# Rescheduling of the shared expert's head groups: where their last stages run at the end of the attention phase, and which steps of the shared phase finish and store the 16 head tiles

A Trainium2 kernel in raw Bass, reviewed for correctness before it was run.

## The reference

~~~python
import numpy as np
import jax
import jax.numpy as jnp
def _softmax(x, axis=-1):
    return jax.nn.softmax(x, axis=axis)
def _gelu(x):
    return jax.nn.gelu(x, approximate=True)
def _silu(x):
    return jax.nn.silu(x)
def _sigmoid(x):
    return jax.nn.sigmoid(x)
def _layernorm(x, axis=-1, eps=1e-05):
    m = jnp.mean(x, axis=axis, keepdims=True)
    v = jnp.var(x, axis=axis, keepdims=True)
    return (x - m) / jnp.sqrt(v + eps)
def _scatter_add(tgt, idx, src, axis=0):
    return tgt.at[idx].add(src)
def _segment_sum(src, seg, n):
    return jax.ops.segment_sum(src, seg, n)
kernel_name = 'mk_lm_tower_d1_tok_ids512_r4_189e75'
def setup_inputs(seed: int=0):
    np.random.seed(seed)
    _w = jnp.asarray
    def _rec_inputs():
        import jax
        import jax.numpy as jnp
        _rk = jax.random.key(seed)
        x = jax.random.randint(jax.random.fold_in(_rk, 1), (128, 128), 0, 12500, jnp.int32)
        return x
    x = _rec_inputs()
    def _L0_tok_setup():
        import jax, jax.numpy as jnp
        import numpy as np
        VOCAB = 12500
        DIM = 128
        NUM_NUM = 250
        key = jax.random.key(seed)
        k1, k2 = jax.random.split(key)
        x = jax.random.randint(k1, (8, 1024), 0, VOCAB, dtype=jnp.int32)
        weight = jax.random.normal(k2, (VOCAB, DIM), dtype=jnp.float32) * 0.1
        ids = jnp.arange(VOCAB)
        is_num = ids < NUM_NUM
        num_value = jnp.where(is_num, ids, 0).astype(jnp.int32)
        return {'x': x, 'weight': weight, 'num_value': num_value, 'is_num': is_num}
    _L0_tok_all = _L0_tok_setup()
    _L0_tok_in = {k: v for k, v in _L0_tok_all.items() if k in ('weight', 'num_value', 'is_num')}
    del _L0_tok_all
    def _L0_attn_setup():
        import jax, jax.numpy as jnp
        import numpy as np
        B, N, DIM = (16, 256, 128)
        H, DH = (8, 64)
        MASK_VAL = -1e-09
        key = jax.random.key(seed)
        ks = jax.random.split(key, 8)
        w = 0.02
        x = jax.random.normal(ks[0], (B, N, DIM), dtype=jnp.float32)
        Wq = jax.random.normal(ks[1], (DIM, H * DH), dtype=jnp.float32) * w
        Wkv = jax.random.normal(ks[2], (DIM, 2 * H * DH), dtype=jnp.float32) * w
        scale = jnp.full((H,), DH ** (-0.5), dtype=jnp.float32)
        mix_pre = jax.random.normal(ks[3], (H, H), dtype=jnp.float32) * w
        mix_post = jax.random.normal(ks[4], (H, H), dtype=jnp.float32) * w
        Wout = jax.random.normal(ks[5], (H * DH, DIM), dtype=jnp.float32) * w
        bout = jnp.zeros((DIM,), dtype=jnp.float32)
        return {'x': x, 'Wq': Wq, 'Wkv': Wkv, 'scale': scale, 'mix_pre': mix_pre, 'mix_post': mix_post, 'Wout': Wout, 'bout': bout}
    _L0_attn_all = _L0_attn_setup()
    _L0_attn_in = {k: v for k, v in _L0_attn_all.items() if k in ('Wq', 'Wkv', 'scale', 'mix_pre', 'mix_post', 'Wout', 'bout')}
    del _L0_attn_all
    def _L0_ffn_setup():
        import math
        import jax, jax.numpy as jnp
        import numpy as np
        B, T, D, FF, E = (32, 256, 128, 512, 8)
        CAPACITY_FACTOR = 1.25
        CAP = int(math.ceil(CAPACITY_FACTOR * B * T / E))
        def _bank_residual(x2, Wr, br, W1, b1, W2, b2):
            N, d = x2.shape
            e = Wr.shape[1]
            logits = x2 @ Wr + br
            probs = jax.nn.softmax(logits, axis=-1)
            expert = jnp.argmax(probs, axis=-1)
            gate = jnp.take_along_axis(probs, expert[:, None], axis=-1)[:, 0]
            oneh = jax.nn.one_hot(expert, e, dtype=x2.dtype)
            pos = (jnp.cumsum(oneh, axis=0) * oneh).sum(-1).astype(jnp.int32) - 1
            keep = pos < CAP
            slot = expert.astype(jnp.int32) * CAP + jnp.minimum(pos, CAP - 1)
            xd = jnp.where(keep[:, None], x2, 0.0)
            buf = jnp.zeros((e * CAP, d), x2.dtype).at[slot].add(xd)
            buf = buf.reshape(e, CAP, d)
            h = jax.nn.gelu(jnp.einsum('ecd,edf->ecf', buf, W1) + b1[:, None, :], approximate=False)
            out = jnp.einsum('ecf,efd->ecd', h, W2) + b2[:, None, :]
            y = out.reshape(e * CAP, d)[slot]
            return y * (gate * keep.astype(x2.dtype))[:, None]
        key = jax.random.key(seed)
        ks = jax.random.split(key, 18)
        s = 0.02
        inp = {'x': jax.random.normal(ks[0], (B, T, D), dtype=jnp.float32), 'Wr_sp': jax.random.normal(ks[1], (D, E)) * s, 'br_sp': jnp.zeros((E,), jnp.float32), 'Wr_fq': jax.random.normal(ks[2], (D, E)) * s, 'br_fq': jnp.zeros((E,), jnp.float32), 'Ws1': jax.random.normal(ks[3], (D, FF)) * s, 'bs1': jnp.zeros((FF,), jnp.float32), 'Ws2': jax.random.normal(ks[4], (FF, D)) * s, 'bs2': jnp.zeros((D,), jnp.float32), 'W1_sp': jax.random.normal(ks[5], (E, D, FF)) * s, 'b1_sp': jnp.zeros((E, FF), jnp.float32), 'W2_sp': jax.random.normal(ks[6], (E, FF, D)) * s, 'b2_sp': jnp.zeros((E, D), jnp.float32), 'W1_fq': jax.random.normal(ks[7], (E, D, FF)) * s, 'b1_fq': jnp.zeros((E, FF), jnp.float32), 'W2_fq': jax.random.normal(ks[8], (E, FF, D)) * s, 'b2_fq': jnp.zeros((E, D), jnp.float32)}
        return inp
    _L0_ffn_all = _L0_ffn_setup()
    _L0_ffn_in = {k: v for k, v in _L0_ffn_all.items() if k in ('Wr_sp', 'br_sp', 'Wr_fq', 'br_fq', 'Ws1', 'bs1', 'Ws2', 'bs2', 'W1_sp', 'b1_sp', 'W2_sp', 'b2_sp', 'W1_fq', 'b1_fq', 'W2_fq', 'b2_fq')}
    del _L0_ffn_all
    return {'x': x, 'L0_tok_weight': _L0_tok_in['weight'], 'L0_tok_num_value': _L0_tok_in['num_value'], 'L0_tok_is_num': _L0_tok_in['is_num'], 'L0_attn_Wq': _L0_attn_in['Wq'], 'L0_attn_Wkv': _L0_attn_in['Wkv'], 'L0_attn_scale': _L0_attn_in['scale'], 'L0_attn_mix_pre': _L0_attn_in['mix_pre'], 'L0_attn_mix_post': _L0_attn_in['mix_post'], 'L0_attn_Wout': _L0_attn_in['Wout'], 'L0_attn_bout': _L0_attn_in['bout'], 'L0_ffn_Wr_sp': _L0_ffn_in['Wr_sp'], 'L0_ffn_br_sp': _L0_ffn_in['br_sp'], 'L0_ffn_Wr_fq': _L0_ffn_in['Wr_fq'], 'L0_ffn_br_fq': _L0_ffn_in['br_fq'], 'L0_ffn_Ws1': _L0_ffn_in['Ws1'], 'L0_ffn_bs1': _L0_ffn_in['bs1'], 'L0_ffn_Ws2': _L0_ffn_in['Ws2'], 'L0_ffn_bs2': _L0_ffn_in['bs2'], 'L0_ffn_W1_sp': _L0_ffn_in['W1_sp'], 'L0_ffn_b1_sp': _L0_ffn_in['b1_sp'], 'L0_ffn_W2_sp': _L0_ffn_in['W2_sp'], 'L0_ffn_b2_sp': _L0_ffn_in['b2_sp'], 'L0_ffn_W1_fq': _L0_ffn_in['W1_fq'], 'L0_ffn_b1_fq': _L0_ffn_in['b1_fq'], 'L0_ffn_W2_fq': _L0_ffn_in['W2_fq'], 'L0_ffn_b2_fq': _L0_ffn_in['b2_fq']}
def reference(x, L0_tok_weight, L0_tok_num_value, L0_tok_is_num, L0_attn_Wq, L0_attn_Wkv, L0_attn_scale, L0_attn_mix_pre, L0_attn_mix_post, L0_attn_Wout, L0_attn_bout, L0_ffn_Wr_sp, L0_ffn_br_sp, L0_ffn_Wr_fq, L0_ffn_br_fq, L0_ffn_Ws1, L0_ffn_bs1, L0_ffn_Ws2, L0_ffn_bs2, L0_ffn_W1_sp, L0_ffn_b1_sp, L0_ffn_W2_sp, L0_ffn_b2_sp, L0_ffn_W1_fq, L0_ffn_b1_fq, L0_ffn_W2_fq, L0_ffn_b2_fq):
    import jax
    import jax.numpy as jnp
    def _L0_tok_ref(x, weight, num_value, is_num):
        import jax, jax.numpy as jnp
        import numpy as np
        VOCAB = 12500
        DIM = 128
        NUM_NUM = 250
        dim = weight.shape[1]
        freqs = jnp.arange(1, dim + 1, dtype=jnp.float32)
        scaled = num_value.astype(jnp.float32) / 1000.0
        sin_table = jnp.sin(scaled[:, None] * freqs[None, :])
        table = jnp.where(is_num[:, None], sin_table, weight)
        return table[x]
    def _L0_attn_ref(x, Wq, Wkv, scale, mix_pre, mix_post, Wout, bout):
        import jax, jax.numpy as jnp
        import numpy as np
        B, N, DIM = (16, 256, 128)
        H, DH = (8, 64)
        MASK_VAL = -1e-09
        b, n, _ = x.shape
        q = (x @ Wq).reshape(b, n, H, DH).transpose(0, 2, 1, 3)
        kv = (x @ Wkv).reshape(b, n, 2, H, DH)
        k = kv[:, :, 0].transpose(0, 2, 1, 3)
        v = kv[:, :, 1].transpose(0, 2, 1, 3)
        dots = jnp.einsum('bhid,bhjd->bhij', q, k) * scale[None, :, None, None]
        eye = jnp.eye(n, dtype=bool)
        dots = jnp.where(eye, jnp.float32(MASK_VAL), dots)
        dots = jnp.einsum('bhij,hg->bgij', dots, mix_pre)
        attn = jax.nn.softmax(dots, axis=-1)
        attn = jnp.einsum('bhij,hg->bgij', attn, mix_post)
        out = jnp.einsum('bhij,bhjd->bhid', attn, v)
        out = out.transpose(0, 2, 1, 3).reshape(b, n, H * DH)
        return out @ Wout + bout
    def _L0_ffn_ref(x, Wr_sp, br_sp, Wr_fq, br_fq, Ws1, bs1, Ws2, bs2, W1_sp, b1_sp, W2_sp, b2_sp, W1_fq, b1_fq, W2_fq, b2_fq):
        import math
        import jax, jax.numpy as jnp
        import numpy as np
        B, T, D, FF, E = (32, 256, 128, 512, 8)
        CAPACITY_FACTOR = 1.25
        CAP = int(math.ceil(CAPACITY_FACTOR * B * T / E))
        def _bank_residual(x2, Wr, br, W1, b1, W2, b2):
            N, d = x2.shape
            e = Wr.shape[1]
            logits = x2 @ Wr + br
            probs = jax.nn.softmax(logits, axis=-1)
            expert = jnp.argmax(probs, axis=-1)
            gate = jnp.take_along_axis(probs, expert[:, None], axis=-1)[:, 0]
            oneh = jax.nn.one_hot(expert, e, dtype=x2.dtype)
            pos = (jnp.cumsum(oneh, axis=0) * oneh).sum(-1).astype(jnp.int32) - 1
            keep = pos < CAP
            slot = expert.astype(jnp.int32) * CAP + jnp.minimum(pos, CAP - 1)
            xd = jnp.where(keep[:, None], x2, 0.0)
            buf = jnp.zeros((e * CAP, d), x2.dtype).at[slot].add(xd)
            buf = buf.reshape(e, CAP, d)
            h = jax.nn.gelu(jnp.einsum('ecd,edf->ecf', buf, W1) + b1[:, None, :], approximate=False)
            out = jnp.einsum('ecf,efd->ecd', h, W2) + b2[:, None, :]
            y = out.reshape(e * CAP, d)[slot]
            return y * (gate * keep.astype(x2.dtype))[:, None]
        b, t, d = x.shape
        x2 = x.reshape(b * t, d)
        shared = jax.nn.gelu(x2 @ Ws1 + bs1, approximate=False) @ Ws2 + bs2
        y = shared
        y = y + _bank_residual(x2, Wr_sp, br_sp, W1_sp, b1_sp, W2_sp, b2_sp)
        y = y + _bank_residual(x2, Wr_fq, br_fq, W1_fq, b1_fq, W2_fq, b2_fq)
        return y.reshape(b, t, d)
    h = _L0_tok_ref(x, L0_tok_weight, L0_tok_num_value, L0_tok_is_num)
    h = h + _L0_attn_ref(_layernorm(h, axis=-1), L0_attn_Wq, L0_attn_Wkv, L0_attn_scale, L0_attn_mix_pre, L0_attn_mix_post, L0_attn_Wout, L0_attn_bout)
    h = h + _L0_ffn_ref(_layernorm(h, axis=-1), L0_ffn_Wr_sp, L0_ffn_br_sp, L0_ffn_Wr_fq, L0_ffn_br_fq, L0_ffn_Ws1, L0_ffn_bs1, L0_ffn_Ws2, L0_ffn_bs2, L0_ffn_W1_sp, L0_ffn_b1_sp, L0_ffn_W2_sp, L0_ffn_b2_sp, L0_ffn_W1_fq, L0_ffn_b1_fq, L0_ffn_W2_fq, L0_ffn_b2_fq)
    return h
_drawn_inputs = setup_inputs
def setup_inputs(seed=0):
    import zlib
    import numpy as np
    out = dict(_drawn_inputs(seed))
    spreads = {'L0_attn_scale': (0.125, 0.6),
     'L0_attn_bout': (0.0, 0.1),
     'L0_ffn_br_sp': (0.0, 0.283),
     'L0_ffn_br_fq': (0.0, 0.359),
     'L0_ffn_bs1': (0.0, 0.293),
     'L0_ffn_bs2': (0.0, 0.1),
     'L0_ffn_b1_sp': (0.0, 2.0),
     'L0_ffn_b2_sp': (0.0, 0.579),
     'L0_ffn_b1_fq': (0.0, 2.0),
     'L0_ffn_b2_fq': (0.0, 0.568)}
    factors = {'L0_attn_Wq': 8.0,
     'L0_attn_Wkv': 8.0,
     'L0_attn_mix_pre': 8.0,
     'L0_attn_mix_post': 6.934,
     'L0_attn_Wout': 7.85,
     'L0_ffn_W1_sp': 6.315,
     'L0_ffn_W1_fq': 6.499}
    for name, (base, spread) in spreads.items():
        noise = np.random.default_rng([zlib.crc32(name.encode()), seed]).standard_normal(out[name].shape)
        drawn = base * np.exp(spread * noise) if base else spread * noise
        out[name] = jnp.asarray(drawn.astype(out[name].dtype))
    for name, factor in factors.items():
        out[name] = (out[name] * factor).astype(out[name].dtype)
    return out
~~~

## The kernel before

This version passed the check below.

Parts that the change does not touch are left out, as marked.

~~~python
from contextlib import ExitStack
import concourse.bass as bass
from concourse import mybir
F32 = mybir.dt.float32
F32R = mybir.dt.float32r
BF16 = mybir.dt.bfloat16
I32 = mybir.dt.int32
U8 = mybir.dt.uint8
ALU = mybir.AluOpType
ACT = mybir.ActivationFunctionType
X_AXIS = mybir.AxisListType.X
P = 128
VOCAB, D = 12500, 128
B, N = 128, 128
TILES = B * N // P
H, DH = 8, 64
HD = H * DH
HC = HD // P
E, FF = 8, 512
FC = FF // P
CAP = 1280
ROWS = E * CAP
BANKS = 2
RE = BANKS * E
EPS = 1e-5
MASK_VAL = -1e-9
TWO_PI_HI = 6.28125
TWO_PI_LO = 0.0019353071795864769
INV_TWO_PI = 0.15915494309189535
ROUND = 12582912.0
PI_BELOW = 3.1415925
HEAD = 8
ZERO_ROWS = 10
FILLS = ROWS // P // ZERO_ROWS
DROPPED = 1 << 20
GROUP = 2 * P
EACH = CAP // GROUP
RING = EACH
BATCH = 8
LATE = TILES - 2 * BATCH
VP = 125
VR = VOCAB // VP
VC = 10
def need(eng, sem, count, most=None):
    if isinstance(count, int):
        if most is not None:
            count = min(count, most)
        if count <= 0:
            return
    eng.wait_ge(sem, count)
def need_apart(eng, sem, count):
    need(eng, sem, count)
    if not isinstance(count, int):
        eng.nop(nofuse=True)
class Chain:
# ... lines 56 to 60 left out
    def wait(self, apart=False):
        if self.at is None:
            self.eng.wait_ge(self.sem, self.n)
        else:
            i, first, per, before = self.at
            self.eng.wait_ge(self.sem, i * per + (self.n - first * per))
# ... lines 67 to 90 left out
def build(nc, x, weight, num_value, is_num, Wq, Wkv, scale, mix_pre, mix_post, Wout, bout,
          Wr_sp, br_sp, Wr_fq, br_fq, Ws1, bs1, Ws2, bs2,
          W1_sp, b1_sp, W2_sp, b2_sp, W1_fq, b1_fq, W2_fq, b2_fq, out):
    table = nc.dram_tensor("table", (VOCAB, D), F32).ap()
    sent = [nc.dram_tensor(f"sent_{b}", (ROWS, D), F32).ap() for b in ("sp", "fq")]
    answered = [nc.dram_tensor(f"answered_{b}", (ROWS, D), F32).ap() for b in ("sp", "fq")]
    with ExitStack() as whole:
        def keep(name, shape, dt=F32):
            return whole.enter_context(nc.sbuf_tensor(name, shape, dt))
# ... lines 100 to 109 left out
        first.loaded, first.s_hi, first.s_lo = (whole.enter_context(nc.semaphore(n)) for n in ("w_loaded", "w_hi", "w_lo"))
        with ExitStack() as s:
            zeros = s.enter_context(nc.sbuf_tensor("zeros", [P, ZERO_ROWS * D], F32))
            s_zeroed = s.enter_context(nc.semaphore("s_zeroed"))
            C = RouterConstants(lambda n, shape, dt=F32: s.enter_context(nc.sbuf_tensor(n, shape, dt)))
            mats = {n: s.enter_context(nc.sbuf_tensor(n, [P, H * D], F32R))
                    for n in ("M_hi", "M_lo", "N_hi", "N_lo")}
            masked = [s.enter_context(nc.sbuf_tensor(f"masked{k}", [P, H * N], F32)) for k in range(2)]
            off_diag = s.enter_context(nc.sbuf_tensor("off_diag", [P, N], I32))
# ... lines 119 to 124 left out
        s_in = [whole.enter_context(nc.semaphore(f"in{k}")) for k in range(RING)]
# ... lines 126 to 144 left out
def load_expert(sp, weights, e, slot, sem):
    W1, b1, W2, b2 = weights
    if len(W1.shape) == 3:
        W1, b1, W2, b2 = (t[bass.ds(e, 1)] for t in weights)
        src = (W1.rearrange("o d f -> (o d) f"), b1.rearrange("o (c p) -> p (o c)", p=P),
               W2.rearrange("o (c p) d -> p (o c) d", p=P), b2.to_broadcast([P, D]))
    else:
        src = (W1, b1.rearrange("(c p) -> p c", p=P), W2.rearrange("(c p) d -> p c d", p=P),
               b2.rearrange("(o d) -> o d", o=1).to_broadcast([P, D]))
# ... lines 154 to 159 left out
def setup(nc, x, weight, num_value, is_num, Wq, Wkv, scale, mix_pre, mix_post, Wout,
          bout, Wr_sp, br_sp, Wr_fq, br_fq, table, sent, ident, ids, mats, masked, off_diag, h_sb, zeros, C):
    CH = VC * D
    CHUNKS = VR // VC
    with ExitStack() as s:
        def sb(name, shape, dt=F32):
            return s.enter_context(nc.sbuf_tensor(name, shape, dt))
        def sem(name):
            return s.enter_context(nc.semaphore(name))
# ... lines 169 to 194 left out
        ps_t = [s.enter_context(nc.psum_tensor(f"ps_t{k}", [P, 512], F32)) for k in range(3)]
        ps_m = s.enter_context(nc.psum_tensor("ps_m", [P, H * D], F32))
        ps_n = s.enter_context(nc.psum_tensor("ps_n", [P, H * D], F32))
        ps_c = s.enter_context(nc.psum_tensor("ps_c", [P, 512], F32))
# ... lines 199 to 272 left out
        def _(act):
# ... lines 274 to 280 left out
            for c in range(CHUNKS):
# ... lines 282 to 292 left out
                if c in (HC + 1, CHUNKS - 1):
                    w = int(c == CHUNKS - 1)
                    act.wait_ge(s_M, w + 1)
                    nc.scalar.activation(mats["MN"[w] + "_hi"][:, :], (ps_m, ps_n)[w][:, :], ACT.Copy).then_inc(s_hi, 1)
# ... lines 297 to 360 left out
                    dve.wait_ge(s_coefd, 1)
                    link.inc(nc.vector.tensor_copy(ids[:, :], ps_c[:, 256:384]))
                    link(nc.vector.tensor_copy(diag[:, :], ps_c[:, 128:128 + H]))
                    for k in range(2):
                        link.inc(nc.vector.tensor_copy(masked[k][:, :].rearrange("p (g j) -> p g j", g=H),
                                                       diag[:, :].unsqueeze(2).to_broadcast([P, H, N])))
            put_sines(CHUNKS - 1)
            dve.wait_ge(s_hi, 2)
            for ps, m in ((ps_m, "M"), (ps_n, "N")):
                link.inc(nc.vector.tensor_tensor(mats[m + "_lo"][:, :], ps[:, :], mats[m + "_hi"][:, :].bitcast(F32), ALU.subtract))
            dve.wait_ge(s_rank, 1)
            link(nc.vector.tensor_copy(C.rank[:, :], C.rank_i[:, :]))
def send(nc, sent, x2, to_row, t, b, sem):
    c = (t % BATCH) * BANKS + b
    nc.gpsimd.indirect_dma_start(
        sent[b], bass.IndirectOffsetOnAxis(ap=to_row[(t // BATCH) % 2][:, c:c + 1], axis=0),
        x2[t % 16][:, :], None, bounds_check=ROWS - 1, oob_is_err=False).then_inc(sem, 16)
def attention(nc, bank, shared, first, C, table, sent, ident, h_sb, ids, slots, gates, norm2,
              x2, to_row, mats, masked, off_diag, zeros, s_zeroed):
    BODY, FIRST, LAST, LEAD, END = 16, 2, 7, 12, TILES + 20
    GROUPS, QUADS = TILES // 2, TILES // 4
    LOGIT_COL, CUM_COL = D, D + BATCH * RE
    with ExitStack() as s:
        def sb(name, shape, dt=F32):
            return s.enter_context(nc.sbuf_tensor(name, shape, dt))
        def pb(name, cols):
            return s.enter_context(nc.psum_tensor(name, [P, cols], F32))
        def sem(name):
            return s.enter_context(nc.semaphore(name))
        chosen, carry, rank, mv1, mv2, var = C.chosen, C.carry, C.rank, C.mv1, C.mv2, C.var
        got = [sb(f"got{k}", [P, D]) for k in range(8)]
        gi = [sb(f"gi{k}", [P, 4], I32) for k in range(2)]
        x1 = [sb(f"x1_{k}", [P, 2 * D]) for k in range(2)]
        xT_hi = sb("xT_hi", [P, 4, 2 * N], F32R)
        xT_lo = sb("xT_lo", [P, 4, 2 * N], F32R)
        w_hi = [sb(f"w_hi{k}", [P, 2, H, N], F32R) for k in range(2)]
        w_lo = [sb(f"w_lo{k}", [P, 2, H, N], F32R) for k in range(2)]
        nmax = [sb(f"nmax{k}", [P, H]) for k in range(2)]
        expd = [sb(f"expd{k}", [P, H * N]) for k in range(2)]
        total = [sb(f"total{k}", [P, H]) for k in range(4)]
        rtotal = [sb(f"rtotal{k}", [P, H]) for k in range(2)]
        prob = [sb(f"prob{k}", [P, H * N]) for k in range(2)]
        probT = [sb(f"probT{k}", [P, H * N]) for k in range(2)]
        u = [sb(f"u{k}", [P, H * D]) for k in range(2)]
        x2T = sb("x2T", [P, 4 * N])
        stat = [sb(f"stat{k}", [P, 6]) for k in range(8)]
        rstd = [sb(f"rstd{k}", [P, 8]) for k in range(2)]
        logits = sb("logits", [P, BATCH * RE])
        work = sb("work", [P, BATCH * RE])
        work2 = sb("work2", [P, BATCH * RE])
        expo = sb("expo", [P, BATCH * RE])
        counts = sb("counts", [P, (BATCH + 1) * RE])
        top = sb("top", [P, BATCH * BANKS])
        gate = sb("gate", [P, BATCH * BANKS])
        key = sb("key", [P, BATCH * BANKS])
        place = sb("place", [P, BATCH * BANKS])
        slot = sb("slot", [P, BATCH * BANKS])
        over = sb("over", [P, BATCH * BANKS])
        ps_s = pb("ps_s", H * N)
        ps_ut = pb("ps_ut", H * D)
        ps_w = [pb(f"ps_w{k}", 512) for k in range(2)]
        ps_x = pb("ps_x", 512)
        ps_o = pb("ps_o", 512)
        ws1, ws2, bs1_c = sb("ws1", [P, FF]), sb("ws2", [P, FC, D]), sb("bs1_c", [P, FC])
        ws1_hi, ws1_lo = w_hi[0][:, 0, 0:FC, :], w_lo[0][:, 0, 0:FC, :]
        AFTER = {132: (0,), 133: (1,), 134: (2,), 135: (3,), 136: (4,), 137: (5,), 138: range(6, HEAD + 2)}
        names = ("head_w", "head_hi", "head_made", "head_turned", "head_xhi", "head_xlo", "head_up", "head_gelu",
                 "head_down", "head_out", "scored", "copied", "maxed", "expd", "rtot", "normed", "turned", "turn_out", "u_made", "u_out",
                 "pv", "h1", "w_made", "w_hi", "w_lo", "x_made", "x_turned", "xhi", "xlo", "stat1", "stat2",
                 "rstd", "x2", "x2_turned", "x2T", "logit", "logit_out", "chosen", "cum", "cum_out", "routed",
                 "gate_in", "gate_exp", "resid", "chain", "pchain")
        S = {n: sem("a_" + n) for n in names}
        s_got = [sem(f"a_got{k}") for k in range(8)]
        s_sent = [sem(f"a_sent{k}") for k in range(8)]
        block = s.enter_context(nc.Block())
        def live(i, k):
            return not isinstance(i, int) or 0 <= BODY * i + k < TILES
        def tile(i, k):
            return i * BODY + k
        def group(i, k):
            return i * (BODY // 2) + k // 2
        def head_stages(i, k):
            return AFTER.get(k, ()) if isinstance(i, int) else ()
        def hidden(t, f):
            return t[:, f * GROUP:(f + 1) * GROUP]
        def quad(i, k):
            return i * (BODY // 4) + k // 4
        def batch(i, k):
            return i * (BODY // BATCH) + k // BATCH
        def landed(i, k):
            return (i * (BODY // 8) + k // 8 + 1) * 16
        @block.sync
        def _(sp):
            load_expert(sp, bank, 0, first, first.loaded)
            W1, b1, W2, _ = shared
            for dst, src in ((ws1[:, :], W1), (ws2[:, :, :], W2.rearrange("(c p) d -> p c d", p=P)),
                             (bs1_c[:, :], b1.rearrange("(c p) -> p c", p=P))):
                sp.dma_start(dst, src, allow_slow_non_contiguous=True).then_inc(S["head_w"], 16)
            for b in range(BANKS):
                z_t = sent[b].rearrange("(p n r) d -> n p (r d)", p=P, r=ZERO_ROWS)
                for n in range(FILLS):
                    sp.wait_ge(S["scored"], b * FILLS + n + 1)
                    sp.dma_start(z_t[n], zeros[:, :]).then_inc(s_zeroed, 16)
        @block.gpsimd
        def _(pool):
            link = Chain(pool, S["pchain"])
            def step(i, k):
                j = k % 4
                if live(i, k - 2):
                    need(pool, S["rtot"], tile(i, k - 1))
                    need(pool, S["turned"], tile(i, k - 3))
                    nc.gpsimd.tensor_tensor(prob[k % 2][:, :].rearrange("p (g j) -> p g j", g=H),
                                            expd[k % 2][:, :].rearrange("p (g j) -> p g j", g=H),
                                            rtotal[k % 2][:, :].unsqueeze(2).to_broadcast([P, H, N]),
                                            ALU.mult).then_inc(S["normed"], 1)
                if live(i, k + 10):
                    if (k + 10) % 4 == 0:
                        q = quad(i, k + 10)
                        if (not isinstance(i, int)) or q >= 2:
                            for b in range(4):
                                pool.wait_ge(s_got[(k + 10 + b) % 8], landed(i, k + 2 + b))
                        link(nc.gpsimd.tensor_copy(gi[((k + 10) // 4) % 2][:, :], ids[:, bass.ds(tile(i, k + 10), 4)]))
                    need(pool, S["x_made"], group(i, k + 2) + 1)
                    need_apart(pool, S["resid"], tile(i, k + 3))
                    nc.gpsimd.indirect_dma_start(
                        got[(k + 10) % 8][:, :], None, table,
                        bass.IndirectOffsetOnAxis(ap=gi[((k + 10) // 4) % 2][:, (k + 10) % 4:(k + 10) % 4 + 1], axis=0),
                    ).then_inc(s_got[(k + 10) % 8], 16)
                if live(i, k + 7):
                    pool.wait_ge(s_got[(k + 7) % 8], landed(i, k + 7))
                    nc.gpsimd.tensor_tensor(h_sb[:, bass.ds(tile(i, k + 7) * D, D)], got[(k + 7) % 8][:, :],
                                            C.bout_b[:, :], ALU.add).then_inc(S["resid"], 1)
                if j == 0 and (live(i, k + 4) or live(i, k - 8)):
                    if live(i, k + 4):
                        need(pool, S["stat1"], quad(i, k + 4) + 1)
                    if live(i, k - 8):
                        need(pool, S["stat2"], quad(i, k - 8) + 1)
                    need(pool, S["x_made"], group(i, k), GROUPS)
                    need(pool, S["x2"], group(i, k - 12), GROUPS)
                    if not isinstance(i, int):
                        pool.nop(nofuse=True)
                    m1, m2 = mv1[(k // 4 + 1) % 2], mv2[(k // 4) % 2]
# ... lines 503 to 505 left out
                if live(i, k - 20):
                    t = k - 20
                    if isinstance(i, int) and t == 0:
                        pool.wait_ge(s_zeroed, 16 * BANKS * FILLS)
                    need_apart(pool, S["routed"], batch(i, t) + 1)
                    late = isinstance(i, int) and tile(i, t) >= LATE
                    for b in range(1 if late else BANKS):
                        send(nc, sent, x2, to_row, t, b, s_sent[t // 2 % 8])
            pipelined(pool, step, BODY, FIRST, LAST, LEAD, END, link, PCHAIN)
# ... lines 515 to 517 left out
        def _(pe):
            def step(i, k):
                j = k % 4
                if j == 0 and live(i, k - 12):
                    need(pe, S["x2T"], quad(i, k - 12) + 1)
                    need(pe, S["h1"], tile(i, k - 4), TILES)
# ... lines 524 to 526 left out
                    mm.then_inc(S["logit"], 1)
                if k % BATCH == 2 and live(i, k - 18):
                    need(pe, S["chosen"], batch(i, k - 18) + 1)
                    need(pe, S["h1"], tile(i, k - 4), TILES)
# ... lines 531 to 548 left out
                if live(i, k - 3):
# ... lines 550 to 553 left out
                    mm.then_inc(S["turned"], 1)
                if k % 2 and live(i, k + 3):
                    m = group(i, k + 3)
                    need(pe, S["x_made"], m + 1)
# ... lines 558 to 574 left out
                if live(i, k - 4):
                    need(pe, S["turn_out"], tile(i, k - 3))
                    need(pe, S["u_out"], tile(i, k - 3))
                    need(pe, S["h1"], tile(i, k - 4))
                    if j == 0 and live(i, k - 12):
                        need(pe, S["logit_out"], quad(i, k - 12) + 1)
                    if k % BATCH == 2 and live(i, k - 18):
                        need(pe, S["cum_out"], batch(i, k - 18) + 1)
                    for g in range(H):
# ... lines 584 to 586 left out
                if live(i, k - 3):
# ... lines 588 to 595 left out
                    mm.then_inc(S["u_made"], 1)
                if j == 2 and live(i, k - 10):
                    need(pe, S["x2"], group(i, k - 10) + 2)
                    need(pe, S["xlo"], group(i, k + 2) + 1, GROUPS)
                    for b in range(4):
                        mm = nc.tensor.transpose(ps_x[:, b * N:(b + 1) * N], x2[(k - 10 + b) % 16][:, :], ident[:, :])
                    mm.then_inc(S["x2_turned"], 1)
                for n in head_stages(i, k):
                    if n < HEAD:
                        pe.wait_ge(S["head_made"], n + 1)
                        need(pe, S["head_xlo"], n - 1)
# ... lines 607 to 610 left out
                        mm.then_inc(S["head_turned"], 1)
                    if 0 <= n - 1 < HEAD:
                        m = n - 1
                        pe.wait_ge(S["head_xlo"], m + 1)
# ... lines 615 to 621 left out
                        mm.then_inc(S["head_up"], 1)
                    if 0 <= n - 2 < HEAD:
                        m = n - 2
                        pe.wait_ge(S["head_gelu"], m + 1)
# ... lines 626 to 633 left out
        def _(act):
            def step(i, k):
# ... lines 636 to 643 left out
                if live(i, k - 4):
                    need(act, S["u_made"], tile(i, k - 3))
                    need(act, S["pv"], tile(i, k - 5))
                    nc.scalar.activation(u[k % 2][:, :], ps_ut[:, :], ACT.Copy).then_inc(S["u_out"], 1)
                if j == 3 and live(i, k - 11):
                    q = quad(i, k - 11)
                    need(act, S["x2_turned"], q + 1)
# ... lines 651 to 660 left out
                if live(i, 2 * (k // 2 + 1)):
                    m = k // 2 + 1
                    for q in (2 * (k % 2), 2 * (k % 2) + 1):
                        need(act, S["w_made"], group(i, 2 * m) * 4 + q + 1)
                        need(act, S["scored"], tile(i, 2 * m) - 2)
                        nc.scalar.activation(w_hi[m % 2][:, :, 2 * q:2 * q + 2, :].rearrange("p b g j -> p g b j"),
                                             ps_w[q % 2][:, :].rearrange("p (g b j) -> p g b j", g=2, b=2),
                                             ACT.Copy).then_inc(S["w_hi"], 1)
                if k % 2 and live(i, k + 3):
                    m = group(i, k + 3)
                    need(act, S["x_turned"], m + 1)
                    need(act, S["u_made"], tile(i, k + 3) - 6)
                    nc.scalar.activation(xT_hi[:, ((k + 3) // 2) % 4, :], ps_x[:, 0:2 * N], ACT.Copy).then_inc(S["xhi"], 1)
                if live(i, k - 1):
                    exps(range(3, 8)).then_inc(S["expd"], 1)
                if k % BATCH == 1 and live(i, k - 17):
                    need(act, S["gate_in"], batch(i, k - 17) + 1)
                    nc.scalar.activation(expo[:, :], work[:, :], ACT.Exp).then_inc(S["gate_exp"], 1)
                for n in head_stages(i, k):
                    if n < HEAD:
                        act.wait_ge(S["head_turned"], n + 1)
                        need(act, S["head_up"], n - 3)
                        nc.scalar.activation(xT_hi[:, n % 4, :], ps_ut[:, (n % 2) * 512:(n % 2) * 512 + GROUP],
                                             ACT.Copy).then_inc(S["head_xhi"], 1)
                    if 0 <= n - 1 < HEAD:
                        m = n - 1
                        act.wait_ge(S["head_up"], m + 1)
# ... lines 688 to 694 left out
        def _(dve):
# ... lines 696 to 700 left out
            def step(i, k):
                j = k % 4
                if live(i, k - 2):
                    need(dve, S["expd"], tile(i, k - 1))
                    need(dve, S["normed"], tile(i, k - 3))
                    nc.vector.reciprocal(rtotal[k % 2][:, :], total[(k - 2) % 4][:, :]).then_inc(S["rtot"], 1)
                if j == 0 and live(i, k - 12):
                    c = (k - 12) % BATCH * RE
                    need(dve, S["logit"], quad(i, k - 12) + 1)
                    nc.vector.tensor_tensor(logits[:, c:c + 4 * RE].rearrange("p (t e) -> p t e", t=4),
                                            ps_o[:, LOGIT_COL + c:LOGIT_COL + c + 4 * RE].rearrange("p (t e) -> p t e", t=4),
                                            C.br_b[:, :].unsqueeze(1).to_broadcast([P, 4, RE]), ALU.add).then_inc(S["logit_out"], 1)
                if k % BATCH == 2 and live(i, k - 18):
                    need(dve, S["cum"], batch(i, k - 18) + 1)
                    nc.vector.tensor_tensor(counts[:, :].rearrange("p (t e) -> p t e", e=RE),
# ... lines 716 to 737 left out
                next(route, None)
                if j in (1, 2) and live(i, k - 8 - (j == 1)):
                    t0 = k - 8 - (j == 1)
                    if j == 1:
# ... lines 742 to 750 left out
                    if j == 2:
# ... lines 752 to 754 left out
                        link.inc(nc.vector.tensor_copy(n2[:, :, 1], rstd[a][:, 4:8]))
                if k % 2 == 0 and live(i, k + 4):
                    need(dve, S["rstd"], quad(i, k) + 2)
                    need(dve, S["x_turned"], group(i, k + 2))
# ... lines 759 to 773 left out
                if live(i, k + 8):
                    link.wait(apart=True)
                    ins = nc.vector.bn_aggr(mv1[((k + 8) // 4) % 2][:, k % 4, :], stat[j][:, :])
                    if j == 3:
                        ins.then_inc(S["stat1"], 1)
                    else:
                        link.inc(ins)
                if live(i, k - 4):
                    need_apart(dve, S["h1"], tile(i, k - 3))
                    link.inc(nc.vector.bn_stats(stat[4 + j][:, :], hk))
                if k % 2 and live(i, k + 3):
                    need(dve, S["xhi"], group(i, k + 3) + 1)
                    c = ((k + 3) // 2) % 4
                    nc.vector.tensor_tensor(xT_lo[:, c, :], ps_x[:, 0:2 * N], xT_hi[:, c, :].bitcast(F32), ALU.subtract).then_inc(S["xlo"], 1)
                if live(i, k - 4):
                    link.wait(apart=True)
                    ins = nc.vector.bn_aggr(mv2[((k - 4) // 4) % 2][:, k % 4, :], stat[4 + j][:, :])
                    if j == 3:
                        ins.then_inc(S["stat2"], 1)
                    else:
                        link.inc(ins)
                for _ in route:
# ... lines 796 to 804 left out
                for n in head_stages(i, k):
                    if n == 0:
# ... lines 807 to 812 left out
                        link.inc(nc.vector.tensor_tensor(ws1_lo, w, ws1_hi.bitcast(F32), ALU.subtract))
                    if n + 1 < HEAD:
                        head_norm(n + 1)
                    if n < HEAD:
                        dve.wait_ge(S["head_xhi"], n + 1)
                        nc.vector.tensor_tensor(xT_lo[:, n % 4, :], ps_ut[:, (n % 2) * 512:(n % 2) * 512 + GROUP],
                                                xT_hi[:, n % 4, :].bitcast(F32), ALU.subtract).then_inc(S["head_xlo"], 1)
                    if 0 <= n - 2 < HEAD:
                        m = n - 2
                        h = h_sb[:, m * GROUP:(m + 1) * GROUP]
                        dve.wait_ge(S["head_down"], m + 1)
                        nc.vector.tensor_tensor(h, ps_w[m % 2][:, 0:GROUP], h, ALU.add).then_inc(S["head_out"], 1)
            def router(i, k):
                at = k % BATCH
                if not live(i, k - 16 - at):
                    return
                if at == 0:
# ... lines 830 to 871 left out
            pipelined(dve, step, BODY, FIRST, LAST, LEAD, END, link, VCHAIN)
            dve.wait_ge(first.loaded, 64)
            split_expert(nc, dve, first, first.s_hi, first.s_lo, 1)
            link.wait()
def feed_forward(nc, which, banks, first, bs2, sent, x2, to_row, answered, ident, h_sb, slots, gates, norm2, acc,
                 rows, s_in, out):
    routed = which < 2
    name = ("sp", "fq", "sh")[which]
    G = GROUP
    GROUPS = EACH * E if routed else B * N // G - HEAD
    BODY, FIRST, LAST = (2 * EACH, 1, GROUPS // (2 * EACH) - 1) if routed else (4, 1, GROUPS // 4 - 1)
    PER = BODY * TILES // GROUPS if routed else 2 * BODY
    LOADS = 64
    BEFORE = which * E
    INDICES = 4 if which == 2 else 2
    with ExitStack() as s:
        def sb(n, shape, dt=F32):
            return s.enter_context(nc.sbuf_tensor(f"{name}_{n}", shape, dt))
        def sem(n):
            return s.enter_context(nc.semaphore(f"{name}_{n}"))
        slot = [first, ExpertSlot(sb, 1) if routed else None]
        xT_hi = [sb(f"xT_hi{k}", [P, G], F32R) for k in range(2)]
        xT_lo = [sb(f"xT_lo{k}", [P, G], F32R) for k in range(2)]
        hid = [sb(f"hid{k}", [P, FC, G]) for k in range(2)]
        res = [sb(f"res{k}", [P, 2, D]) for k in range(2)]
        back = [sb(f"back{k}", [P, D]) for k in range(8)] if which else []
        back_i = [sb(f"back_i{k}", [P, 8], I32) for k in range(INDICES)]
        part = [sb(f"part{k}", [P, 2, D]) for k in range(2)]
        ps_x = [s.enter_context(nc.psum_tensor(f"{name}_ps_x{k}", [P, 512], F32)) for k in range(2)]
        ps_h = [s.enter_context(nc.psum_tensor(f"{name}_ps_h{k}", [P, FC, G], F32)) for k in range(2)]
        ps_o = [s.enter_context(nc.psum_tensor(f"{name}_ps_o{k}", [P, 512], F32)) for k in range(2)]
        S = {n: sem(n) for n in ("turned", "xhi", "xlo", "up", "gelu", "down", "out")}
        S.update({n: sem(n) for n in (("index", "added", "late"), ("index", "added"), ("index", "rows", "part"))[which]})
        S["w_hi"], S["w_lo"] = first.s_hi, first.s_lo
        s_w = [first.loaded, sem("loaded") if routed else None]
        s_put = [sem(f"put{k}") for k in range(2)]
        s_back = [sem(f"back{k}") for k in range(8)] if which else []
        if which == 2:
            one_i, one_back, one_out = sb("one_i", [P, 1], I32), sb("one_back", [P, D]), sb("one_out", [P, D])
            for n in ("one_index", "one_back", "one_out", "one_put"):
                S[n] = sem(n)
        block = s.enter_context(nc.Block())
        def live(i, k):
            return not isinstance(i, int) or 0 <= BODY * i + k < GROUPS
        def group(i, k):
            return i * BODY + k
        def expert(i, k):
            return i * 2 + k // EACH if routed else 0
        def opens(k):
            return k % EACH == 0
        def side(w):
            return (w // EACH) % 2 if routed else 0
        def opening(i, a):
            return routed and opens(a) and (not isinstance(i, int) or 0 < BODY * i + a <= GROUPS)
        def loads(i, a):
            return (i + a // (2 * EACH) + 1 + (which * E // 2 if side(a) == 0 else 0)) * LOADS
        def gathered(k):
            return range(k * PER // BODY, (k + 1) * PER // BODY)
        def tile(i, t):
            return i * PER + t + (0 if routed else 2 * HEAD)
        def round_of(i, t, ring):
            return i * (PER // ring) + t // ring
        def head_tile(i, k):
            if which < 2:
                return None
            if isinstance(i, int) and k in (1, GROUPS - 3):
                return (2 * HEAD - 1, 0) if k == 1 else (2 * HEAD - 2, GROUPS // 4)
            if k % 4 != 3 or not live(i, k):
                return None
            return i + k // 4, i + k // 4 + 1 + (isinstance(i, int) and k == GROUPS - 1)
        def dram_rows(t, i, k):
            return t[bass.ds((group(i, k) + (0 if routed else HEAD)) * G, G), :].rearrange("(s p) d -> p s d", p=P)
        @block.sync
        def _(sp):
            if which == 0:
                sp.dma_start(part[0][:, 0, :], bs2.rearrange("(o d) -> o d", o=1).to_broadcast([P, D])).then_inc(S["index"], 16)
            def step(i, k):
                a = k + 4
                if opening(i, a):
                    need(sp, S["w_lo"], expert(i, a) - 1 + BEFORE)
                    need_apart(sp, S["down"], group(i, a) - EACH)
                    need_apart(sp, S["out"], group(i, a) - EACH)
                    if isinstance(i, int) and group(i, a) == GROUPS:
                        load_expert(sp, banks[which + 1], 0, slot[0], s_w[0])
                    else:
                        load_expert(sp, banks[which], expert(i, a), slot[side(a)], s_w[side(a)])
                if routed and live(i, a) and not (which == 1 and isinstance(i, int) and group(i, a) < 4):
                    need(sp, S["turned"], group(i, a) - RING + 1)
                    sp.dma_start(rows[a % RING][:, :, :], dram_rows(sent[which], i, a)).then_inc(s_in[a % RING], 16)
                if which == 0 and isinstance(i, int) and 0 <= group(i, a) - GROUPS < 4:
                    sp.wait_ge(S["turned"], group(i, a) - RING + 1)
                    sp.wait_ge(S["late"], 16 * (TILES - LATE))
                    sp.dma_start(rows[a % RING][:, :, :], dram_rows(sent[1], i, a - GROUPS)).then_inc(s_in[a % RING], 16)
                if live(i, k - 1):
                    need(sp, S["out"], group(i, k))
                    dst = dram_rows(answered[which], i, k - 1) if routed else dram_rows(out, i, k - 1)
                    sp.dma_start(dst, res[(k - 1) % 2][:, :, :]).then_inc(s_put[(k - 1) % 2], 16)
                if head_tile(i, k - 2):
                    t, n = head_tile(i, k - 2)
                    need(sp, S["one_out"], n + 1)
                    sp.dma_start(out[bass.ds(t * P, P), :], one_out[:, :]).then_inc(S["one_put"], 16)
            pipelined(sp, step, BODY, FIRST, LAST, 4, GROUPS + 2)
            for k in range(2):
                sp.wait_ge(s_put[k], 16 * GROUPS // 2)
            if which == 2:
                sp.wait_ge(S["one_put"], 16 * 2 * HEAD)
        @block.tensor
        def _(pe):
            def step(i, k):
                if live(i, k + 1):
                    c = (k + 1) % 2
                    if routed:
                        pe.wait_ge(s_in[(k + 1) % RING], (i * (BODY // RING) + (k + 1) // RING + 1 + which * GROUPS // RING) * 16)
                    else:
                        need(pe, S["rows"], group(i, k + 1) + 1)
                    need(pe, S["xlo"], group(i, k))
                    for b in range(2):
                        mm = nc.tensor.transpose(ps_x[c][:, b * P:(b + 1) * P], rows[(k + 1) % (RING if routed else 2)][:, b, :], ident[:, :])
                    mm.then_inc(S["turned"], 1)
                if live(i, k):
                    c, w = k % 2, side(k)
                    need(pe, S["xlo"], group(i, k) + 1)
                    need(pe, S["w_lo"], expert(i, k) + 1 + BEFORE)
                    need(pe, S["gelu"], group(i, k) - 1)
                    for f in range(FC):
                        hi, lo = slot[w].w1_hi[:, f * P:(f + 1) * P], slot[w].w1_lo[:, f * P:(f + 1) * P]
                        nc.tensor.matmul(ps_h[c][:, f, :], hi, xT_hi[c][:, :], start=True, stop=False)
                        nc.tensor.matmul(ps_h[c][:, f, :], lo, xT_hi[c][:, :], start=False, stop=False)
                        mm = nc.tensor.matmul(ps_h[c][:, f, :], hi, xT_lo[c][:, :], start=False, stop=True)
                    mm.then_inc(S["up"], 1)
                if live(i, k - 1):
                    c, w = (k - 1) % 2, side(k - 1)
                    need(pe, S["gelu"], group(i, k))
                    need(pe, S["out"], group(i, k) - 2)
                    for b in range(2):
# ... lines 1007 to 1009 left out
                    mm.then_inc(S["down"], 1)
            pipelined(pe, step, BODY, FIRST, LAST, 4, GROUPS + 2)
        @block.scalar
        def _(act):
            def step(i, k):
# ... lines 1015 to 1019 left out
                if live(i, k):
# ... lines 1021 to 1025 left out
                    ins.then_inc(S["gelu"], 1)
            pipelined(act, step, BODY, FIRST, LAST, 4, GROUPS + 2)
        @block.vector
        def _(dve):
            def step(i, k):
                a = k + 2
                if opening(i, a):
                    dve.wait_ge(s_w[side(a)], loads(i, a))
                    need(dve, S["up"], group(i, a) - EACH)
                    split_expert(nc, dve, slot[side(a)], S["w_hi"], S["w_lo"], expert(i, a) + 1 + BEFORE)
                if not routed and live(i, k + 2):
                    need(dve, S["turned"], group(i, k) + 1)
                    for b in range(2):
# ... lines 1039 to 1043 left out
                if live(i, k + 1):
                    c = (k + 1) % 2
                    need(dve, S["xhi"], group(i, k) + 2)
                    nc.vector.tensor_tensor(xT_lo[c][:, :], ps_x[c][:, 0:G], xT_hi[c][:, :].bitcast(F32), ALU.subtract).then_inc(S["xlo"], 1)
                if which == 1 and live(i, k - 1):
                    for t in gathered(k - 1):
                        n = tile(i, t)
# ... lines 1051 to 1054 left out
                if live(i, k - 1):
# ... lines 1056 to 1067 left out
                    if which == 2:
                        need(dve, S["part"], group(i, k))
                        plus = part[c][:, :, :]
                    else:
                        plus = slot[side(k - 1)].b2_b[:, :].unsqueeze(1).to_broadcast([P, 2, D])
                    nc.vector.tensor_tensor(res[c][:, :, :], ps_o[c][:, 0:G].rearrange("p (b d) -> p b d", b=2), plus,
# ... lines 1074 to 1080 left out
                if head_tile(i, k):
                    t, n = head_tile(i, k)
                    need(dve, S["one_out"], n)
                    nc.vector.tensor_copy(one_i[:, :], slots[:, bass.ds(t * 2 + 1, 1)]).then_inc(S["one_index"], 1)
                a = k + (3 if which == 2 else 1)
                if which and live(i, a):
                    ts = gathered(a)
                    nc.vector.tensor_copy(back_i[a % INDICES][:, 0:2 * len(ts)],
                                          slots[:, bass.ds(tile(i, ts[0]) * 2, 2 * len(ts))]).then_inc(S["index"], 1)
            pipelined(dve, step, BODY, FIRST, LAST, 4, GROUPS + 2)
        @block.gpsimd
        def _(pool):
# ... lines 1093 to 1106 left out
            def step(i, k):
                if head_tile(i, k):
                    _, n = head_tile(i, k)
                    need_apart(pool, S["one_index"], n + 1)
                    nc.gpsimd.indirect_dma_start(one_back[:, :], None, answered[bank],
                                                 bass.IndirectOffsetOnAxis(ap=one_i[:, 0:1], axis=0)).then_inc(S["one_back"], 16)
                a = k + (2 if which == 2 else 0)
                if not live(i, a):
                    return
                ts = gathered(a)
                c = a % INDICES
                need_apart(pool, S["index"], group(i, a) + 1)
                for n, t in enumerate(ts):
                    nc.gpsimd.indirect_dma_start(back[t % 8][:, :], None, answered[bank],
                                                 bass.IndirectOffsetOnAxis(ap=back_i[c][:, 2 * n + bank:2 * n + bank + 1], axis=0)
                                                 ).then_inc(s_back[t % 8], 16)
            pipelined(pool, step, BODY, FIRST, LAST, 4, GROUPS + 2)
PCHAIN = 12
VCHAIN = 92
_INS = ["x", "L0_tok_weight", "L0_tok_num_value", "L0_tok_is_num", "L0_attn_Wq", "L0_attn_Wkv", "L0_attn_scale",
# ... lines 1127 to 1129 left out
def kernel(**inputs):
# ... lines 1131 to 1135 left out
    for name in _INS:
        a = np.ascontiguousarray(inputs[name])
        arrays[f"in_{name}"] = a
        args.append(nc.dram_tensor(f"in_{name}", a.shape, mybir.dt.from_np(a.dtype), kind="ExternalInput").ap())
    out = nc.dram_tensor("out_0", (B, N, D), F32, kind="ExternalOutput").ap()
# ... lines 1141 to 1144 left out
~~~

## The change

The first sixteen tiles get their shared-expert result early, in the tail of the attention phase. The change holds stages 5 to 9 of that work back to step 139, so that the last batch's gate and cumulative-count steps at 137 and 138 run first and the final sends are not delayed. In the shared phase it moves the gather, add and store of these sixteen tiles, all but tile 15's, to earlier steps: three now in the prologue, one per loop trip at `k % 4 == 1`, and the last at step 53. This leaves the final steps of the kernel with less to do.

~~~diff
--- before.py
+++ after.py
@@ -422,9 +422,9 @@
         ps_x = pb("ps_x", 512)
         ps_o = pb("ps_o", 512)
         ws1, ws2, bs1_c = sb("ws1", [P, FF]), sb("ws2", [P, FC, D]), sb("bs1_c", [P, FC])
         ws1_hi, ws1_lo = w_hi[0][:, 0, 0:FC, :], w_lo[0][:, 0, 0:FC, :]
-        AFTER = {132: (0,), 133: (1,), 134: (2,), 135: (3,), 136: (4,), 137: (5,), 138: range(6, HEAD + 2)}
+        AFTER = {132: (0,), 133: (1,), 134: (2,), 135: (3,), 136: (4,), 139: range(5, HEAD + 2)}
         names = ("head_w", "head_hi", "head_made", "head_turned", "head_xhi", "head_xlo", "head_up", "head_gelu",
                  "head_down", "head_out", "scored", "copied", "maxed", "expd", "rtot", "normed", "turned", "turn_out", "u_made", "u_out",
                  "pv", "h1", "w_made", "w_hi", "w_lo", "x_made", "x_turned", "xhi", "xlo", "stat1", "stat2",
                  "rstd", "x2", "x2_turned", "x2T", "logit", "logit_out", "chosen", "cum", "cum_out", "routed",
@@ -933,13 +933,13 @@
             return i * (PER // ring) + t // ring
         def head_tile(i, k):
             if which < 2:
                 return None
-            if isinstance(i, int) and k in (1, GROUPS - 3):
-                return (2 * HEAD - 1, 0) if k == 1 else (2 * HEAD - 2, GROUPS // 4)
-            if k % 4 != 3 or not live(i, k):
+            if isinstance(i, int) and k in (-1, 1, 3):
+                return (2 * HEAD - 2, 0, 2 * HEAD - 1)[(k + 1) // 2], (k + 1) // 2
+            if k % 4 != 1 or not live(i, k):
                 return None
-            return i + k // 4, i + k // 4 + 1 + (isinstance(i, int) and k == GROUPS - 1)
+            return i + k // 4, i + k // 4 + 2
         def dram_rows(t, i, k):
             return t[bass.ds((group(i, k) + (0 if routed else HEAD)) * G, G), :].rearrange("(s p) d -> p s d", p=P)
         @block.sync
         def _(sp):
~~~

## The check

The check is the build for the chip, then a run in the instruction-level simulator with its race detector on. The run must end, and the outputs must be finite and agree with the reference within bounds. The ways it can end:

A. it passes
B. a data race: two accesses to the same memory (SBUF, PSUM or DRAM) that nothing orders, a PSUM bank conflict among them
C. a semaphore race: a wait that different increments can meet, or an increment or clear that is not ordered with a wait and can change what the wait sees
D. deadlock or hang: instructions wait on each other for ever, whether the build finds the cycle, the simulator stops, or the run times out
E. NaN or inf turns up in an output or on the way
F. wrong values: finite, but they differ from the reference by more than the check allows
G. a read of memory that was never written or still holds another tile's data, or an access out of bounds
H. the build refuses the kernel: no space, an operand or instruction that the hardware rules do not allow, or a check of the builder such as low-precision accumulation
I. the chip stops the program with an error

## The review, before the run

`pipelined` is not shown. Its arguments and the guards imply a prologue of `step(0, k)` for k from -LEAD up to FIRST*BODY, a hardware loop over i from FIRST up to but not including LAST, and an epilogue with absolute k from LAST*BODY to END. Loop trips carry a non-int `i`. Attention's FIRST=2 is the smallest trip where `k - 20` is non-negative. LAST must be exclusive, or the loop's look-ahead would pass the last group.

**AFTER schedule.** Stages 0 to 9 each still occur once: 0–4 at 132–136 and 5–9 at 139.
- Every engine that runs these stages (PE, ACT and DVE) iterates the same `head_stages(i, k)`, so the order of stages per engine is unchanged. `range(6, HEAD + 2)` already ran several stages in one step.
- END is 148, so step 139 exists on each of these engines.
- At 139, `live(i, k - 11)` and `live(i, k - 4)` are false. The last cum matmul is at 138 and the last gate exponential at 137; both now precede these stages.
- The waits on `head_made`, `head_turned`, `head_xlo`, `head_up`, `head_gelu` and `head_down` count by n, not by k. Reuse of `ps_ut`, `xT_hi` and `ps_w` stays guarded.
- The stages are outside the loop, so VCHAIN per trip does not change.

No fault found here.

**head_tile, enumerated at offset 0.** In phase 2, GROUPS = 56, BODY = 4, FIRST = 1, LAST = 13. The prologue is k = -4..3, the loop i = 1..12, the epilogue k = 52..57.
- k=-1 gives (14, 0), k=1 gives (0, 1), k=3 gives (15, 2).
- Loop k=1 gives (i, i+2), which is tiles 1..12 with n = 3..14.
- k=53 gives (13, 15).
- k=-3 and k=57 fall to `live` and give None.

That is sixteen tiles and n = 0..15, so the index copy and the gather, both at `head_tile(i, k)`, cover everything.

**head_tile at the consumers' offsets.** The store uses `head_tile(i, k - 2)`.
- The items at -1 and 1 are stored at prologue steps 1 and 3.
- The loop item at k=1 is stored at k=3 of the same trip, and 53 at 55.
- The item at k=3 falls due at absolute step 5, which is loop trip i=1, k=1. There the call is `head_tile(i, -1)` with a non-int i. The special branch needs `isinstance(i, int)`, and `-1 % 4` is 3, so `if k % 4 != 1` returns None. Tile 15 has no store.

The old code survived the same crossing because its periodic residue was 3: `head_tile(i, -1)` gave (i-1, i), exactly the prologue's k=3 item. The old prologue special at k=1 was stored at k=3, still inside the prologue.

**Counts.** The stores total 15, so `one_put` reaches 240 at most. `sp.wait_ge(S["one_put"], 16 * 2 * HEAD)` asks for 256, and the sync queue cannot finish.

An earlier stop is likely. The add that raises `one_out` is in omitted DVE lines. It must come after the gather of its step, so presumably it uses `head_tile(i, k - 1)`. For k=3 that lands on trip 1, k=0, again `head_tile(i, -1)` and None. `one_out` then stays at 2, while at trip 1, k=1 the index copy does `need(dve, S["one_out"], n)` with n=3. DVE waits for an increment that only DVE can make, and the other engines back up behind it. Whatever the hidden offset is, the missing store alone leaves the final wait unmet.

**Races before that point.** `one_i` is rewritten only after `one_out` reaches n, and the gather waits on `one_index` n+1. `one_back` is thus not overwritten before use for n=0..2. PSUM use in the shared phase is untouched.

**Shapes, space and numerics.** No allocation, dtype or operand changes. Tile 15's rows would be missing from `out`, but the run has to end before values are compared.

The least trustworthy place is the `(-1, 1, 3)` special case: its k=3 entry crosses into the loop at the shifted calls.

Chances: A 5%, B 2%, C 2%, D 86%, E 1%, F 2%, G 1%, H 1%, I 0%.

Forecast: D

## The result

The version deadlocked.

~~~text
DeadlockException: Deadlock detected!
simulate(): machine quiescent with 5 timeline(s) still parked — deadlock:
  core 0 I-15744: parked on SemWait { wait: SyncWait { sync_type: semaphore, id: 236, ant_name: Some("sh_rows"), wait_mode: sem_ge_reg, wait_value: None, wait_reg: Some("PE_tmp_15741") }, receive_overhead_ns: 12 }
  core 0 I-15980: parked on SemWait { wait: SyncWait { sync_type: semaphore, id: 228, ant_name: Some("sh_turned"), wait_mode: sem_ge_reg, wait_value: None, wait_reg: Some("Activation_tmp_15977") }, receive_overhead_ns: 4 }
  core 0 I-16636: parked on SemWait { wait: SyncWait { sync_type: semaphore, id: 248, ant_name: Some("sh_one_index"), wait_mode: sem_ge_reg, wait_value: None, wait_reg: Some("Pool_tmp_16633") }, receive_overhead_ns: 8 }
  core 0 I-16923: parked on SemWait { wait: SyncWait { sync_type: semaphore, id: 234, ant_name: Some("sh_out"), wait_mode: sem_ge_reg, wait_value: None, wait_reg: Some("SP_tmp_15478") }, receive_overhead_ns: 0 }
  core 0 I-16947: parked on SemWait { wait: SyncWait { sync_type: semaphore, id: 250, ant_name: Some("sh_one_out"), wait_mode: sem_ge_reg, wait_value: None, wait_reg: Some("DVE_tmp_16299") }, receive_overhead_ns: 11 }
  Core 0: DVE waits for an instruction of its own.
  The program has branches, so an instruction said to be still to come may never run.
  Core 0: DVE is stuck at I-16947 (FusedRegOps, just before kernel.py:1084): sh_one_out (Sem250) is 2 and must be >= 3. DVE I-16408 (TensorScalarPtr, kernel.py:1079) would add 1, but comes 24 instructions after this wait, on the same engine; 1 more instruction would add to it.
  Core 0: PL is stuck at I-16636 (EventSemaphore, just before kernel.py:1111): sh_one_index (Sem248) is 3 and must be >= 4. DVE I-16302 (TensorCopy, kernel.py:1084) would add 1, but comes 1 instruction after I-16947, where DVE is stuck; 1 more instruction would add to it.
  Core 0: SP is stuck at I-16923 (FusedRegOps, just before kernel.py:968): sh_out (Sem234) is 5 and must be >= 6. DVE I-16199 (TensorTensor, kernel.py:1073) adds 1 on each pass of its loop, and DVE is stuck in that loop at I-16947; 8 more instructions would add to it.
  Core 0: PE is stuck at I-15744 (EventSemaphore, just before kernel.py:989): sh_rows (Sem236) is 8 and must be >= 9. DVE I-16124 (TensorScalarPtr, kernel.py:1040) adds 1 on each pass of its loop, and DVE is stuck in that loop at I-16947; 5 more instructions would add to it.
  ... the rest is left out
~~~

## The repair

A later version passed the same check. Against the failing version:

~~~diff
--- before.py
+++ after.py
@@ -928,20 +928,20 @@
         def gathered(k):
             return range(k * PER // BODY, (k + 1) * PER // BODY)
         def tile(i, t):
             return i * PER + t + (0 if routed else 2 * HEAD)
         def round_of(i, t, ring):
             return i * (PER // ring) + t // ring
         def head_tile(i, k):
             if which < 2:
                 return None
-            if isinstance(i, int) and k in (-1, 1, 3):
-                return (2 * HEAD - 2, 0, 2 * HEAD - 1)[(k + 1) // 2], (k + 1) // 2
+            if isinstance(i, int) and k in (-3, -1, 1):
+                return (2 * HEAD - 2, 2 * HEAD - 1, 0)[(k + 3) // 2], (k + 3) // 2
             if k % 4 != 1 or not live(i, k):
                 return None
             return i + k // 4, i + k // 4 + 2
         def dram_rows(t, i, k):
             return t[bass.ds((group(i, k) + (0 if routed else HEAD)) * G, G), :].rearrange("(s p) d -> p s d", p=P)
         @block.sync
         def _(sp):
             if which == 0:
                 sp.dma_start(part[0][:, 0, :], bs2.rearrange("(o d) -> o d", o=1).to_broadcast([P, D])).then_inc(S["index"], 16)
~~~

## Why

**The fault.** The change gives `head_tile` a special entry at prologue step 3: `if isinstance(i, int) and k in (-1, 1, 3):`. The users of `head_tile` do not all call it at offset 0. The store calls `head_tile(i, k - 2)`, so the item of step 3 falls due at absolute step 5. With BODY 4 and FIRST 1 that step is loop trip i=1, k=1. There `i` is not an int and the argument is -1. The special branch is skipped, `-1 % 4` is 3, and `if k % 4 != 1 or not live(i, k):` returns None. Tile 15, n=2, is gathered but never finished or stored.

**How the message comes about.** The three prologue index copies (steps -1, 1, 3) bring `sh_one_index` to 3. Only two adds run, so `sh_one_out` is 2. The next item is `i + k // 4 + 2`, n=3 on trip 1. DVE's index copy waits at `need(dve, S["one_out"], n)`, three against two.

In code order this wait (just before kernel.py:1084) stands before the next add that DVE would reach. The tool puts that add (kernel.py:1079) "24 instructions after this wait, on the same engine". DVE waits on itself.

The other counts fix the place.
- `sh_out` is 5: groups 0 to 4 are done, which are steps 1 to 5.
- `sh_rows` is 8: rows are made two steps ahead, so steps up to 5 have run.
- Both put DVE at step 5, that is trip 1, k=1.

The rest follow from DVE.
- Pool waits for `sh_one_index` 4, the gather of n=3.
- PE waits for the ninth `sh_rows`.
- SP waits for `sh_out` 6, which is its step 6. SP is therefore past step 5 without stopping on `one_out` 3. A store of n=2 there would have held it, so that store does not exist.

Had the add of n=2 run and only its store been missing, the remaining fifteen stores could bring `one_put` to 240 at most, against a final wait of 256 (not run).

The old code crossed the same edge safely. Its residue was 3, so `head_tile(1, -1)` inside the loop gave (0, 1), the item of prologue step 3. Its special entry at step 1 was stored at step 3.

**The repair.** `k in (-3, -1, 1)`, with the tuple and index shifted to match, moves the three entries (n = 0, 1, 2) two steps earlier. Their stores fall at -1, 1 and 3, all in the prologue. Adds one or two steps later fall there too. `one_out` is then 3 when trip 1, k=1 asks for it. The sixteen stores give 256. This cures the cause: no wait was loosened and no count changed. The tuple also puts tile 15 second and tile 0 third; any order with n = 0, 1, 2 would satisfy the counts (not run).

The `AFTER` line of the change has nothing to do with it. The repair leaves it as it is, and that version passes.

**Not settled.** The lines that hold the add are left out. An offset of one or of two steps fits every count, and both lose n=2. The body of `pipelined` is left out as well; the counts agree with a loop that starts at step 4.

## On a chip

A chip would hang too, because DVE would wait for an increment that stands behind the wait in its own instruction stream. The Trainium skill, "DVE: scalar operands, raw-bit mode, write accounting and state across instructions", describes that queue as in order, and "Debugging Trainium Hangs" lists unsatisfiable semaphore waits as a cause of hangs; no chip run is shown.

## The review in hindsight

The review was right in letter and cause. The deciding step was to evaluate `head_tile` at each caller's offset as well as at 0: "There the call is `head_tile(i, -1)` with a non-int i. The special branch needs `isinstance(i, int)`, and `-1 % 4` is 3, so `if k % 4 != 1` returns None."

At offset 0 the enumeration is complete, sixteen tiles with n = 0 to 15, and a check that stopped there would have passed the change. The review also showed why the old residue 3 survived the same crossing.

It forecast the actual stop in numbers: `one_out` stuck at 2, with n=3 wanted at trip 1, k=1. It marked the offset of the hidden add as a presumption and rested the verdict on the visible store. The run stopped at the earlier of its two places, as it had called likely. No real flaw.

## What to carry to other kernels

When a pipelined step function has special cases for the prologue, evaluate each one at every look-back offset that its users apply, and see whether any use lands inside the hardware loop, where the index is no longer an int. Where the special case asks for an int index, as here, an item whose index copy runs in the prologue and whose add or store falls due in the loop survives only if the periodic rule gives the same item at the negative argument. When the residue of such a rule changes, recount each semaphore's increments against its waits at the first loop trip and at the end.
